# A change to a kernel

A Trainium2 kernel in raw Bass. Each change is traced through the code before it is run; then its result is given, and at the end why.

## The inputs

From the reference program:

~~~python
kernel_name = 'mk_gnn_resnorm_d4_gnn_r32_f1d2d3'
~~~

The reference program's inputs, by name, type and shape:

~~~text
x: float32 [3125, 64]
src: int32 [100000]
dst: int32 [100000]
edge_type_32: int32 [100000]
L0_gnn_W1a: float32 [64, 128]
L0_gnn_b1a: float32 [128]
L0_gnn_W1b: float32 [128, 128]
L0_gnn_b1b: float32 [128]
L0_gnn_W2a: float32 [128, 128]
L0_gnn_b2a: float32 [128]
L0_gnn_W2b: float32 [128, 64]
L0_gnn_b2b: float32 [64]
L1_gnn_relation_emb: float32 [32, 64]
L1_gnn_W: float32 [128, 64]
L2_gnn_W: float32 [64, 64]
L2_gnn_att_src: float32 [64]
L2_gnn_att_dst: float32 [64]
L2_gnn_bias: float32 [64]
L2_gnn_W_ih: float32 [192, 64]
L2_gnn_W_hh: float32 [192, 64]
L2_gnn_b_ih: float32 [192]
L2_gnn_b_hh: float32 [192]
L3_gnn_W0: float32 [3, 64, 128]
L3_gnn_b0: float32 [128]
L3_gnn_W1: float32 [3, 128, 128]
L3_gnn_b1: float32 [128]
L3_gnn_W2: float32 [3, 128, 128]
L3_gnn_b2: float32 [128]
L3_gnn_W3: float32 [3, 128, 64]
L3_gnn_b3: float32 [64]
L3_gnn_ln_g: float32 [3, 128]
L3_gnn_ln_b: float32 [3, 128]
~~~

## The kernel

This version passes the check below. Parts that the changes do not touch are left out, as marked.

~~~python
# ... lines 1 to 3 stand in the diff
from concourse import mybir
F32, F16, BF16 = mybir.dt.float32, mybir.dt.float16, mybir.dt.bfloat16
I32 = mybir.dt.int32
ALU = mybir.AluOpType
ACT = mybir.ActivationFunctionType
AXX = mybir.AxisListType.X
P = 128
N, D, E, NREL = 3125, 64, 100000, 32
NB = -(-N // P)
NPAD = NB * P
NT = -(-E // P)
TG = 4
NG = -(-NT // TG)
TP = NG * TG
RB = -(-NT // P)
LAST = E - (NT - 1) * P
WIN = 16
NWIN = NPAD // WIN
TGA = 2
SLOTS = 5
MAGIC = 12582912.0
NGA = -(-NT // TGA)
ASTEPS = NGA + NWIN - 1
BSTEPS = NG + NB - 1
LO = 2048.0
BIG = 1.0e30
EPS = 1e-5
SLOPE = 0.2
HELD = 3
RG = 44
SB = 4
ROW = D + 1 + NREL
# ... lines 36 to 42 stand in the diff
        self.sem, self.step, self.base = sem, step, 0
    def at(self, i=0):
        return self.base + (i + 1) * self.step
    def close(self, n):
        self.base += n * self.step
class Order:
    def __init__(self, eng, sem):
        self.eng, self.sem, self.n = eng, sem, 0
    def mark(self, ins):
        ins.then_inc(self.sem, 1)
        self.n += 1
        return self.n
    def __call__(self, ins):
        self.eng.wait_ge(self.sem, self.mark(ins))
class Kit:
    def __init__(self, nc, ctx):
        self.nc, self.ctx = nc, ctx
        self.pe, self.dve, self.act, self.pool, self.sp = nc.tensor, nc.vector, nc.scalar, nc.gpsimd, nc.sync
        self.known = {}
        self.V = Order(self.dve, ctx.enter_context(nc.semaphore("vector_order")))
        self.A = Order(self.act, ctx.enter_context(nc.semaphore("scalar_order")))
        self.G = Order(self.pool, ctx.enter_context(nc.semaphore("gpsimd_order")))
        self.stages = [(e, Order(e, ctx.enter_context(nc.semaphore(n + "_stage"))))
                       for e, n in ((self.pe, "tensor"), (self.dve, "vector"), (self.act, "scalar"), (self.pool, "gpsimd"))]
    def sig(self, name, step=1):
        if name not in self.known:
            self.known[name] = Signal(self.ctx.enter_context(self.nc.semaphore(name)), step)
        return self.known[name]
    def meet(self, names):
        engines = [{"pe": self.pe, "dve": self.dve, "act": self.act, "pool": self.pool, "sp": self.sp}[n] for n in names.split()]
        ends = [(o.sem, o.mark(e.drain())) for e, o in self.stages if e in engines]
        for e in engines:
            for sem, n in ends:
                e.wait_ge(sem, n)
# ... lines 77 to 79 left out
    at = [start]
# ... lines 81 to 90 left out
    carve.at = lambda: at[0]
    return carve
def load_row(k, eng, row, least, most):
    return k.nc.values_load_multi_w_load_instructions(
        row, engines=[eng.engine], min_val=least, max_val=most,
        skip_runtime_bounds_check_because="the walk's steps stay in range by how they are counted")[1]
def constants(k, sb, first, cst):
    iota_i = first("iota_i", [P, 512], I32)
    pcol_i = first("pcol_i", [P, 1], I32)
    cst.iota = sb("iota", [P, 256], F32)
    cst.pcol = sb("pcol", [P, 1], F32)
    cst.iota16 = sb("iota16", [P, NB * WIN], F16)
    cst.ident = sb("ident", [P, P], F32)
    cst.ident16 = sb("ident16", [P, P], F16)
    cst.ones = sb("ones", [P, P], F32)
# ... lines 106 to 109 left out
    def on_dve(dve):
# ... lines 111 to 113 left out
        dve.memset(cst.ones[:, :], 1.0)
        k.V(dve.tensor_copy(cst.pcol[:, :], pcol_i[:, :]))
        dve.tensor_scalar(cst.ident[:, :], cst.iota[:, 0:P], cst.pcol[:, :], None, ALU.is_equal)
# ... lines 117 to 119 left out
    k.meet("pe dve act pool sp")
def rank_edges(k, sb, cst, psum, dram, arena, S):
# ... lines 122 to 126 left out
    cols = [first(f"col_{m}", [P, TP], F32) for m in range(3)]
    src_f, dst_f, typ_f = cols
# ... lines 129 to 149 left out
    def on_sp(sp):
        full = (RB - 1) * P
        rest = NT - 1 - full
        for m, (name, _) in enumerate(names):
# ... lines 154 to 164 left out
        V = k.V
# ... lines 166 to 168 left out
    def on_dve(dve):
        V = k.V
# ... lines 171 to 174 left out
        for m, (name, _) in enumerate(names):
# ... lines 176 to 190 left out
        for it in range(len(wide) + 2):
# ... lines 192 to 202 left out
            if it >= 2:
# ... lines 204 to 206 left out
                last = k.V.mark(dve.tensor_tensor(flat[:, c:c + n], mine[:, (it - 1) % 3, 0:n], flat_hot[:, c:c + n], ALU.mult))
        dve.wait_ge(V.sem, last)
# ... lines 209 to 228 left out
        rows = slice(0, NB * SLOTS)
        slot, at = place_f[rows, 0:1], pos_f[rows, 0:NG]
        near, fifth = tile_f[rows, 0:NG], place_f[rows, 4:4 + NG]
# ... lines 232 to 235 left out
        far = float(-(-NT // SLOTS) * SLOTS)
# ... lines 237 to 242 left out
    def on_pe(pe):
        for m in range(3):
            pe.wait_ge(cols_cast.sem, cols_cast.at(m))
            for blk in range(RB):
# ... lines 247 to 249 left out
                pe.transpose(psum[6 + j % 2][:, 0:P], rows_f[:, blk, :], cst.ident[:, :]).then_inc(cols_turned.sem, 1)
# ... lines 251 to 257 left out
    def on_act(act):
        for m in range(3):
            for blk in range(RB):
# ... lines 261 to 263 left out
                act.activation(cols[m][:, blk * P:blk * P + n], psum[6 + j % 2][:, 0:n], ACT.Copy).then_inc(cols_copied.sem, 1)
# ... lines 265 to 286 left out
def schedule(k, sb, scratch, cst, psum, first, tg, n_steps, tag):
# ... lines 288 to 297 left out
    row_made, spread, counted = k.sig("walk_row_made"), k.sig("walk_spread"), k.sig("walk_counted")
    turned, copied, moved = k.sig("walk_turned"), k.sig("walk_copied"), k.sig("walk_moved", 16)
    V = k.V
    def on_dve(dve):
# ... lines 302 to 305 left out
        dve.wait_ge(spread.sem, spread.at())
# ... lines 307 to 311 left out
        dve.wait_ge(turned.sem, turned.at())
# ... lines 313 to 320 left out
    def on_pe(pe):
        pe.wait_ge(row_made.sem, row_made.at())
        pe.matmul(psum[0][:, 0:ng], cst.ones[0:1, :], c_row[0:1, :], start=True, stop=True).then_inc(spread.sem, 1)
        pe.wait_ge(counted.sem, counted.at())
        pe.transpose(psum[0][0:blocks, 0:P], count[:, :], cst.ident[:, :]).then_inc(turned.sem, 1)
# ... lines 326 to 353 left out
def build_adjacency(k, sb, cst, psum, A, S):
# ... lines 355 to 401 left out
        at = turn * (TURN // EACH) + g
# ... lines 403 to 419 left out
    def pe_tiles(pe, g, v, read, last=False):
# ... lines 421 to 425 left out
        ins = pe.matmul(left_v[:, v * LEFT:(v + 1) * LEFT], lanes, tile_hot[0:ROWS, b, 768:NT], start=False, stop=last and v == 1)
# ... lines 427 to 429 left out
        ins = pe.matmul(high_v[:, v * 256:(v + 1) * 256], lanes, tile_hot[0:ROWS, b, 512:768], start=False, stop=last and v == 1)
# ... lines 431 to 455 left out
    def act_part(act, g):
        act.wait_ge(part_made.sem, g + 1)
        act.activation(part[0:ROWS, 1 - g % 2, :], part_v[0:ROWS, :], ACT.Copy).then_inc(part_copied.sem, 1)
    def act_cell(act, at_g, at_j, slot):
        act.activation(cell[:, slot, :], S.cell[:, bass.ds(at_g, TGA)], ACT.Identity, bias=minus_first[:, bass.ds(at_j, 1)]).then_inc(cells_made.sem, 1)
    def act_turn(act, turn, n):
# ... lines 462 to 465 left out
        for i in range(n):
            act.wait_ge(done.sem, i + 1)
            act.activation(A4[:, :, bass.ds(at_j[i], 1), :], psum[i % RING][:, 0:NB * WIN].rearrange("b (a o w) -> b a o w", w=WIN, o=1),
                           ACT.Copy).then_inc(copied.sem, 1)
# ... lines 470 to 531 left out
        ins = pool.tensor_tensor(S.base[:, :], S.base[:, :], beyond[:, :], ALU.add)
# ... lines 533 to 535 left out
def block_sum(pe, A, parts, J, bank, itself=None):
    w = parts.shape[2]
    for a in range(NB):
        ins = pe.matmul(bank[:, 0:w], A[:, a, J * P:(J + 1) * P], parts[:, a, :], start=(a == 0),
                        stop=(a == NB - 1 and itself is None))
    if itself is not None:
        ins = pe.matmul(bank[:, 0:w], itself, parts[:, J, :], start=False, stop=True)
# ... lines 543 to 545 left out
    V = k.V
# ... lines 547 to 556 left out
def layer_norm(k, x, out, work, stat, f, eps=EPS):
    dve, act, V = k.dve, k.act, k.V
    nb = x.shape[1]
# ... lines 560 to 562 left out
    V(dve.tensor_reduce(mean, x, axis=AXX, op=ALU.add))
# ... lines 564 to 568 left out
    V(dve.tensor_reduce(var, work, axis=AXX, op=ALU.add))
# ... lines 570 to 574 left out
def lagged(n, lags):
    for it in range(n + max(lags)):
        for stage, lag in enumerate(lags):
            if 0 <= it - lag < n:
                yield stage, it - lag
def gin_conv(k, sb, cst, psum, A, parts, wa, ba, wb, tag, finish_dve, finish_act):
    w = parts.shape[2] // 2
    hid, out_w = wa.shape[1], wb.shape[1]
    R = 2
    low = sb("low" + tag, [P, R, w], F32)
# ... lines 585 to 588 left out
    turned, zt_made, firsts = k.sig("gin_turned"), k.sig("gin_zt"), k.sig("gin_first")
    mid_made, seconds, outs = k.sig("gin_mid"), k.sig("gin_second"), k.sig("block_out")
    def on_pe(pe):
        for stage, i in lagged(NB, (0, 1, 2, 3)):
# ... lines 593 to 612 left out
        for stage, i in lagged(NB, (0, 1, 2, 3)):
# ... lines 614 to 631 left out
        for stage, i in lagged(NB, (0, 1, 2, 3)):
# ... lines 633 to 645 left out
def layer_gin(k, sb, cst, psum, dram, A, x):
    w1a, w1b = sb("w1a", [D, P], F32), sb("w1b", [P, P], F32)
    w2a, w2b = sb("w2a", [P, P], F32), sb("w2b", [P, D], F32)
    bias = sb("gin_bias", [P, 2], F32)
# ... lines 650 to 715 left out
    dve, V = k.dve, k.V
# ... lines 717 to 739 left out
def hop_tables(k, carve, scratch_at, cst, psum, dram, scores_w, own_parts, h_in):
    rows = carve("table_rows", [P, NB, ROW], F32)
# ... lines 742 to 744 left out
    filled, turned, copied = k.sig("table_filled"), k.sig("nodes_turned"), k.sig("nodes_copied")
    made, evac, out = k.sig("nodes_made"), k.sig("table_evac"), k.sig("table_out", 16)
    parted, lessened = k.sig("table_parted"), k.sig("table_lessened")
    def on_pe(pe):
        for stage, i in lagged(NB, (0, 1)):
# ... lines 750 to 759 left out
        for stage, i in lagged(NB, (0, 1)):
# ... lines 761 to 783 left out
    def on_sp(sp):
        sp.wait_ge(filled.sem, filled.at(NB - 1))
        sp.dma_start(dram["table"].rearrange("(a b) c -> b a c", b=P), rows).then_inc(out.sem, 16)
# ... lines 787 to 798 left out
def hop_edges(k, carve, cst, psum, dram, S, ring, own_parts, acc, hop):
# ... lines 800 to 808 left out
    raw, score = carve("raw_score", [P, SB * TG], F32), carve("score", [P, 2, SB * TG], F32)
    pairs = picked.rearrange("p t m c -> p (t m c)")[:, 0:SB * 2 * P].rearrange("p (s h c) -> p s h c", s=SB, h=2)
    lane = carve("lane", [P, 2, SB, P], F32)
    most, now, fade = carve("step_most", [P, SB], F32), carve("largest_now", [P, 2, SB], F32), carve("fade", [P, 3, SB], F32)
# ... lines 813 to 818 left out
    most_made, rise_made, largest, spread, faded = k.sig("step_most"), k.sig("rise_made"), k.sig("largest_made"), k.sig("largest_spread"), k.sig("fade_made")
    gaps, weighed, summed, added = k.sig("sum_gap"), k.sig("sum_weights"), k.sig("block_summed"), k.sig("block_added")
# ... lines 821 to 823 left out
    lookups, lanes, rows, sums = psum[0:4], psum[4], psum[5], psum[6:8]
    def steps(eng, which, of, b, top):
# ... lines 826 to 828 left out
    def on_pool(pool):
        for g in range(NG):
# ... lines 831 to 838 left out
            if g >= RG:
                pool.wait_ge(summed.sem, summed.at((g - RG + NB - 1) // SB))
            for t in range(tiles[g]):
                j = g * TG + t
                pool.indirect_dma_start(ring[:, j % (RG * TG), :], None, dram["table"],
                                        bass.IndirectOffsetOnAxis(ap=S.dst_i[:, j:j + 1], axis=0)).then_inc(tails[g % 8].sem, 16)
# ... lines 845 to 852 left out
    def on_pe(pe):
        for stage, b in lagged(batches, (3, 0, 2, 1)):
            if stage == 0:
# ... lines 856 to 859 left out
                pe.wait_ge(weighed.sem, weighed.at(b))
# ... lines 861 to 866 left out
                ins.then_inc(summed.sem, 1)
# ... lines 868 to 877 left out
            elif stage == 2:
                pe.wait_ge(largest.sem, largest.at(b * SB + SB - 1))
                if b:
                    pe.wait_ge(gaps.sem, gaps.at(b - 1))
                for s in range(SB):
                    ins = pe.transpose(rows[:, s * P:(s + 1) * P], now[:, b % 2, s:s + 1].to_broadcast([P, P]), cst.ident[:, :])
                ins.then_inc(spread.sem, 1)
# ... lines 885 to 891 left out
    def on_act(act):
        for stage, b in lagged(batches, (5, 4, 3, 0, 2)):
            if stage == 0:
                act.wait_ge(gaps.sem, gaps.at(b))
                act.activation(reach[:, b % 3], reach[:, b % 3], ACT.Exp).then_inc(weighed.sem, 1)
            elif stage == 1:
# ... lines 898 to 900 left out
                act.activation(fade[:, b % 3, :], zero_gap[:, b % 2, :], ACT.Exp, scale=-1.0).then_inc(faded.sem, 1)
            elif stage == 2:
                act.wait_ge(scored.sem, scored.at(b))
                act.wait_ge(hot_made.sem, hot_made.at(b))
                if b >= 3:
                    act.wait_ge(summed.sem, summed.at(b - 3))
                for s in range(SB):
                    for t in range(TG):
                        ins = act.activation(reach[:, b % 3, s, t, :], hot[:, b % 2, s, :, t], ACT.Identity, scale=-FAR,
                                             bias=score[:, b % 2, s * TG + t:s * TG + t + 1])
# ... lines 911 to 918 left out
            elif hop == 0:
                act.wait_ge(own_made.sem, own_made.at(b))
                for s in range(SB):
# ... lines 922 to 924 left out
                    act.activation(counted_out[:, :], hot_t[:, b % 2, s, :], ACT.Copy, accum_out=S.step_count[:, i:i + 1]).then_inc(own_counted.sem, 1)
    def on_dve(dve):
# ... lines 927 to 930 left out
        for stage, b in lagged(batches, (5, 3, 4, 6, 3, 1, 3, 1)):
            if stage == 0:
                dve.wait_ge(spread.sem, spread.at(b))
                dve.wait_ge(paired.sem, paired.at(b))
                dve.tensor_tensor(reach[:, b % 3], reach[:, b % 3],
                                  rows[:, :].rearrange("p (s c) -> p s c", c=P).unsqueeze(2).to_broadcast([P, SB, TG, P]),
                                  ALU.subtract).then_inc(gaps.sem, 1)
            elif stage == 1:
# ... lines 939 to 955 left out
                dve.tensor_reduce(raw[:, :], picked.rearrange("p t m c -> p t (m c)"), axis=AXX, op=ALU.add).then_inc(raws.sem, 1)
# ... lines 957 to 959 left out
                dve.scalar_tensor_tensor(score[:, b % 2, :], raw[:, :], SLOPE, raw[:, :], ALU.mult, ALU.max).then_inc(scored.sem, 1)
            elif stage == 2:
# ... lines 962 to 965 left out
                dve.tensor_reduce(most[:, :], lanes[:, :].rearrange("p (s c) -> p s c", c=P), axis=AXX, op=ALU.max).then_inc(most_made.sem, 1)
                dve.wait_ge(most_made.sem, most_made.at(b))
                if b >= 2:
                    dve.wait_ge(spread.sem, spread.at(b - 2))
                    dve.wait_ge(faded.sem, faded.at(b - 2))
                for s in range(SB):
                    i = b * SB + s
                    before = held[:, bass.ds(at_j[s], 1)]
# ... lines 974 to 976 left out
                    dve.scalar_tensor_tensor(zero_gap[:, b % 2, s:s + 1], before, most[:, s:s + 1], before, ALU.max, ALU.subtract).then_inc(rise_made.sem, 1)
                    dve.wait_ge(rise_made.sem, rise_made.at(i))
                    dve.tensor_copy(before, now[:, b % 2, s:s + 1]).then_inc(largest.sem, 1)
            elif stage == 3:
                at_j = blocks(dve, b)
                dve.wait_ge(summed.sem, summed.at(b))
# ... lines 983 to 1036 left out
    for r in range(8):
        for e in (k.sp, k.dve, k.act, k.pe):
            e.wait_ge(tails[r].sem, tails[r].at(sum(tiles[r::8]) - 1))
# ... lines 1040 to 1047 left out
def attention_hop(k, arena, start, cst, psum, dram, S, scores_w, x, ent, h_in, hop):
# ... lines 1049 to 1051 left out
    at = carve.at()
# ... lines 1053 to 1057 left out
    dve, V = k.dve, k.V
# ... lines 1059 to 1077 left out
    k.meet("pe dve act pool sp")
def layer_attention(k, cst, psum, dram, arena, x, S, keep):
# ... lines 1080 to 1084 left out
    k.meet("pe dve act pool sp")
# ... lines 1086 to 1097 left out
    cst.minus_block = keep("minus_block", [P, NB], F32)
    cst.iota_st = keep("iota_st", [P, P, TG], BF16)
    cst.iota_rel = keep("iota_rel", [P, TG, NREL], BF16)
    cst.block_lane = keep("block_lane", [P, NB], F32)
# ... lines 1102 to 1104 left out
    relation_in, turned, copied, made = k.sig("weights_in", 16), k.sig("nodes_turned"), k.sig("nodes_copied"), k.sig("nodes_made")
    k.meet("pe dve act pool sp")
# ... lines 1107 to 1112 left out
    def on_pe(pe):
        pe.wait_ge(relation_in.sem, relation_in.at(1))
        for m in range(2):
            pe.transpose(psum[m][0:D, 0:D], w_in[:, m, :], cst.ident[0:D, 0:D])
        pe.transpose(psum[2][0:D, 0:NREL], rel_in, cst.ident[0:NREL, 0:NREL]).then_inc(turned.sem, 1)
        for c in range(whole + 1):
            n = min(P, TP - c * P)
            ins = pe.transpose(psum[5 + c // 4][0:n, c % 4 * P:(c % 4 + 1) * P], S.src_f[:, c * P:c * P + n], cst.ident[:, :])
# ... lines 1121 to 1125 left out
    def on_act(act):
        act.wait_ge(turned.sem, turned.at())
        for m in range(2):
            act.activation(w_t[:, m, :], psum[m][0:D, 0:D], ACT.Copy)
        act.activation(rel_t, psum[2][0:D, 0:NREL], ACT.Copy).then_inc(copied.sem, 1)
        act.wait_ge(made.sem, made.at())
        for m in range(2):
            act.activation(scores_w[:, m * NREL:(m + 1) * NREL], psum[3 + m][0:D, 0:NREL], ACT.Copy)
        act.wait_ge(rows_turned.sem, rows_turned.at())
        for c in range(whole + 1):
            n = min(P, TP - c * P)
            ins = act.activation(src_t[0:n, c, :], psum[5 + c // 4][0:n, c % 4 * P:(c % 4 + 1) * P], ACT.Copy, bias=-float(NPAD // 2))
# ... lines 1138 to 1140 left out
        V = k.V
# ... lines 1142 to 1158 left out
    for s in (turned, copied, made):
# ... lines 1160 to 1163 left out
def layer_gat(k, sb, cst, psum, dram, A, x):
    room = lambda st: (lambda name, shape, dt: st.enter_context(k.nc.sbuf_tensor(name, shape, dt)))
    gat = sb("gat", [P, NB, D + 1], F32)
    with ExitStack() as st:
        gat_attention(k, room(st), cst, psum, dram, A, x, gat)
    k.meet("dve act pe sp pool")
    with ExitStack() as st:
        gru_gate(k, room(st), cst, psum, dram, x, gat)
    k.meet("dve act pe sp pool")
def gat_attention(k, sb, cst, psum, dram, A, x, gat):
    w_in = sb("gat_w", [D, D], F32)
    att = sb("gat_att", [P, 2, D], F32)
    xw = sb("gat_xw", [P, NB, D + 1], F32)
    score = sb("gat_score", [P, 3, NB], F32)
    far = sb("gat_far", [P, 1], F32)
    restored = k.sig("adjacency_restored", 16)
    V = k.V
    with ExitStack() as st:
        xt = st.enter_context(k.nc.sbuf_tensor("gat_xt", [D, 2, P], F32))
        prod = st.enter_context(k.nc.sbuf_tensor("gat_prod", [P, NB, D], F32))
        weights = k.sig("weights_in", 16)
        turned, copied, made, kept = k.sig("nodes_turned"), k.sig("nodes_copied"), k.sig("nodes_made"), k.sig("gat_kept")
        def score_act(act):
# ... lines 1187 to 1189 left out
            for i in range(NB):
                act.wait_ge(turned.sem, turned.at(i))
                if i >= 2:
                    act.wait_ge(made.sem, made.at(i - 2))
                act.activation(xt[:, i % 2, :], psum[i % 2][0:D, 0:P], ACT.Copy).then_inc(copied.sem, 1)
        def score_pe(pe):
            for stage, i in lagged(NB, (0, 1)):
                if stage == 0:
                    if i >= 2:
                        pe.wait_ge(copied.sem, copied.at(i - 2))
                    pe.transpose(psum[i % 2][0:D, 0:P], x[:, i, :], cst.ident[:, :]).then_inc(turned.sem, 1)
                else:
                    pe.wait_ge(weights.sem, weights.at(2))
                    pe.wait_ge(copied.sem, copied.at(i))
                    if i >= 2:
                        pe.wait_ge(kept.sem, kept.at(i - 2))
                    pe.matmul(psum[2 + i % 2][:, 0:D], xt[:, i % 2, :], w_in[:, :], start=True, stop=True).then_inc(made.sem, 1)
        def score_dve(dve):
            dve.memset(far[:, :], BIG)
            dve.memset(xw[:, :, D:D + 1], 1.0)
            for i in range(NB):
                dve.wait_ge(made.sem, made.at(i))
                dve.tensor_copy(xw[:, i, 0:D], psum[2 + i % 2][:, 0:D]).then_inc(kept.sem, 1)
            dve.wait_ge(weights.sem, weights.at(2))
            dve.wait_ge(kept.sem, kept.at(NB - 1))
            for m in range(2):
                V(dve.tensor_tensor(prod[:, :, :], xw[:, :, 0:D], att[:, m, :].unsqueeze(1).to_broadcast([P, NB, D]), ALU.mult))
                V(dve.tensor_reduce(score[:, m, :], prod[:, :, :], axis=AXX, op=ALU.add))
        score_act(k.act)
        score_pe(k.pe)
        score_dve(k.dve)
        weights.close(3)
        for s in (turned, copied, made):
            s.close(NB)
# ... lines 1224 to 1365 stand in the diff
    w_in = sb("gru_w_in", [G3 // 2, 2, 2, D], F32)
    w_t = sb("gru_w_t", [D + 1, 2, G3], F32)
    ht = sb("gru_ht", [D + 1, 2, 2, P], F32)
    gate = sb("gru_rz", [P, NB, 2 * D], F32)
    new = sb("gru_new", [P, NB, D], F32)
    h = gat[:, :, 0:D]
    den = cst.stat
    V = k.V
    weights, ones = k.sig("weights_in", 16), k.sig("gru_ones")
    w_turned, w_made = k.sig("gru_w_turned"), k.sig("gru_w_made")
    low_made, bent, h_made = k.sig("elu_low"), k.sig("elu_bent"), k.sig("gru_h")
    turned, copied, made = k.sig("nodes_turned"), k.sig("nodes_copied"), k.sig("nodes_made")
    gated, taken, tanhs = k.sig("gru_gated"), k.sig("gru_taken"), k.sig("gru_tanh")
    def on_sp(sp):
        sp.dma_start(bias[:, :], dram["L2_gnn_bias"].unsqueeze(0).to_broadcast([P, D])).then_inc(weights.sem, 16)
        for m, name in enumerate(("ih", "hh")):
            sp.dma_start(w_in[:, m, :, :], dram["L2_gnn_W_" + name].rearrange("(s q) d -> q s d", s=2)).then_inc(weights.sem, 16)
            sp.dma_start(w_t[D:D + 1, m, :], dram["L2_gnn_b_" + name].unsqueeze(0)).then_inc(weights.sem, 16)
    def on_pe(pe):
        pe.wait_ge(weights.sem, weights.at(4))
        pe.wait_ge(ones.sem, ones.at())
        for m in range(2):
            for s in range(2):
                pe.transpose(psum[2 * m + s][0:D, 0:G3 // 2], w_in[:, m, s, :], cst.ident[0:G3 // 2, 0:G3 // 2]).then_inc(w_turned.sem, 1)
        pe.wait_ge(h_made.sem, h_made.at())
        pe.wait_ge(w_made.sem, w_made.at(3))
        for stage, i in lagged(NB, (0, 1)):
            if stage == 0:
                bank = psum[i % 2]
                if i >= 2:
                    pe.wait_ge(copied.sem, copied.at(i - 2))
                pe.transpose(bank[0:D, 0:P], h[:, i, :], cst.ident[:, :])
                pe.transpose(bank[0:D, P:2 * P], x[:, i, :], cst.ident[:, :]).then_inc(turned.sem, 1)
            else:
                bank = psum[2 + i % 2]
# ... lines 1401 to 1405 left out
                pe.matmul(bank[:, 0:2 * D], hi, w_t[:, 0, 0:2 * D], start=True, stop=False)
                pe.matmul(bank[:, 0:2 * D], xi, w_t[:, 1, 0:2 * D], start=False, stop=True)
                pe.matmul(bank[:, 2 * D:G3], hi, w_t[:, 0, 2 * D:G3], start=True, stop=True)
                pe.matmul(bank[:, G3:4 * D], xi, w_t[:, 1, 2 * D:G3], start=True, stop=True).then_inc(made.sem, 1)
    def on_act(act):
        for m in range(2):
            for s in range(2):
                act.wait_ge(w_turned.sem, w_turned.at(2 * m + s))
                act.activation(w_t[0:D, m, s * G3 // 2:(s + 1) * G3 // 2], psum[2 * m + s][0:D, 0:G3 // 2], ACT.Copy).then_inc(w_made.sem, 1)
        act.wait_ge(low_made.sem, low_made.at())
        act.activation(new[:, :, :], new[:, :, :], ACT.Exp).then_inc(bent.sem, 1)
        for stage, i in lagged(NB, (0, 1)):
            if stage == 0:
                act.wait_ge(turned.sem, turned.at(i))
                if i >= 2:
                    act.wait_ge(made.sem, made.at(i - 2))
                act.activation(ht[0:D, i % 2, :, :], psum[i % 2][0:D, 0:2 * P].rearrange("d (m n) -> d m n", m=2), ACT.Copy).then_inc(copied.sem, 1)
# ... lines 1423 to 1427 left out
    def on_dve(dve):
        dve.memset(ht[D:D + 1, :, :, :], 1.0).then_inc(ones.sem, 1)
        dve.wait_ge(weights.sem, weights.at(4))
        V(dve.tensor_scalar(den[:, 0, :], gat[:, :, D], 1e-30, None, ALU.max))
        V(dve.reciprocal(den[:, 0, :], den[:, 0, :]))
        V(dve.tensor_tensor(h, h, den[:, 0, :].unsqueeze(2).to_broadcast([P, NB, D]), ALU.mult))
        V(dve.tensor_tensor(h, h, bias[:, :].unsqueeze(1).to_broadcast([P, NB, D]), ALU.add))
# ... lines 1435 to 1438 left out
        for i in range(NB):
            bank = psum[2 + i % 2]
            dve.wait_ge(gated.sem, gated.at(i))
            V(dve.tensor_tensor(new[:, i, :], bank[:, G3:4 * D], gate[:, i, 0:D], ALU.mult))
            dve.tensor_tensor(new[:, i, :], new[:, i, :], bank[:, 2 * D:G3], ALU.add).then_inc(taken.sem, 1)
        dve.wait_ge(tanhs.sem, tanhs.at())
        part = gate[:, :, 0:D]
        V(dve.tensor_tensor(part, x[:, :, :], new[:, :, :], ALU.subtract))
# ... lines 1447 to 1454 left out
    for s in (turned, copied, made):
        s.close(NB)
    layer_norm(k, gate[:, :, 0:D], x[:, :, :], new[:, :, :], cst.stat, D)
CHEB_CHUNKS = [(f, min(CW, NB - f)) for f in range(0, NB, CW)]
NC = len(CHEB_CHUNKS)
LAYERS = 3
def layer_cheb(k, sb, cst, psum, dram, A, x_room, x, degree):
    dve, pe, act, sp, V = k.dve, k.pe, k.act, k.sp, k.V
# ... lines 1463 to 1470 left out
    cst.dinv = [root[:, i, :] for i in range(5)]
# ... lines 1472 to 1483 left out
    k.meet("dve act")
# ... lines 1485 to 1489 left out
    act.activation(narrow[0][:, :, 0:D], xs, ACT.Copy).then_inc(x_high.sem, 1)
    dve.wait_ge(x_high.sem, x_high.at())
    dve.tensor_tensor(xs, xs, narrow[0][:, :, 0:D], ALU.subtract).then_inc(x_rest.sem, 1)
    act.wait_ge(x_rest.sem, x_rest.at())
    act.activation(narrow[0][:, :, D:2 * D], xs, ACT.Copy, scale=LO)
    for e in (k.dve, k.act, k.pool):
        e.wait_ge(stored.sem, stored.at())
    k.meet("pe dve act pool sp")
    cheb_convs(k, carver(part_room[1], NB * 2 * D), carver(x_room), cst, psum, dram, A, x, y, narrow, broad, w_now, b_all, gain)
    k.meet("pe dve act pool sp")
# ... lines 1500 to 1503 left out
    cheb_last(k, carver(x_room), cst, psum, A, y, narrow, w_now, b_all)
    k.meet("pe dve act pool sp")
# ... lines 1506 to 1511 left out
    k.meet("pe dve act pool sp")
def gather_chunk(pe, A, parts, cut, chunk, banks, first, last, ready):
    f, n = chunk
    ins = None
    for a in range(first, last):
        ready(a)
        for bank, (c0, c1) in zip(banks, cut):
            ins = pe.matmul(bank[:, 0:n * P], parts[:, a, c0:c1], A[:, a, f * P:(f + n) * P], start=(a == 0), stop=(a == NB - 1))
    return ins
def cheb_convs(k, first_rings, rings, cst, psum, dram, A, x, y, narrow, broad, w_now, b_all, gain):
# ... lines 1522 to 1525 left out
    V = k.V
    w_in, gain_in, w_made = k.sig("weights_in", 16), k.sig("cheb_gain_in", 16), k.sig("cheb_w_made")
    summed, taken, h_turned, turned = k.sig("block_gathered"), k.sig("cheb_taken"), k.sig("nodes_turned"), k.sig("cheb_turned")
    copied, scaled_made, high, rest, low = k.sig("nodes_copied"), k.sig("cheb_scaled"), k.sig("split_high"), k.sig("split_rest"), k.sig("split_low")
# ... lines 1530 to 1564 left out
    def on_pe(pe):
        def turn(q):
# ... lines 1567 to 1583 left out
            ins.then_inc(turned.sem, 1)
# ... lines 1585 to 1601 left out
        for q in range(Q + 1):
            for first, last, behind in ((0, 9, turn), (9, 18, multiply), (18, NB, None)):
                if q < Q:
                    layer, hop, c = turns[q]
                    def ready(a):
                        if c == 0 and a % CW == 0:
                            if hop:
                                pe.wait_ge(low.sem, low.at(half(layer, a // CW)))
                            elif layer:
                                pe.wait_ge(y_low.sem, y_low.at(half(layer - 1, a // CW)))
# ... lines 1612 to 1614 left out
                    if last == NB:
                        ins.then_inc(summed.sem, 1)
                if behind and q:
                    behind(q - 1)
    def on_dve(dve):
        def take(q):
# ... lines 1621 to 1623 left out
            dve.wait_ge(summed.sem, summed.at(q))
# ... lines 1625 to 1633 left out
        def split_sums(q):
# ... lines 1635 to 1637 left out
            dve.wait_ge(turned.sem, turned.at(i))
            if i:
                dve.wait_ge(low.sem, low.at(i - 1))
# ... lines 1641 to 1652 left out
            dve.tensor_tensor(s, s, parts_of(layer, 1)[:, f:f + n, 0:w], ALU.subtract).then_inc(rest.sem, 1)
        def add_up(q):
            layer, hop, c = turns[q]
            f, n = CHEB_CHUNKS[c]
            if hop == 0 and c == 0:
# ... lines 1658 to 1660 left out
                dve.tensor_tensor(w_now[0:width(layer), 0, :], w_now[0:width(layer), 0, :], w_now[0:width(layer), 2, :], ALU.subtract).then_inc(w_made.sem, 1)
# ... lines 1662 to 1668 left out
        def norm(q):
# ... lines 1670 to 1675 left out
            dve.tensor_tensor(v, v, wide(stat(0, f, n), n), ALU.subtract).then_inc(centred.sem, 1)
# ... lines 1677 to 1706 left out
    def on_act(act):
        for s in range(1, Q + 1):
# ... lines 1709 to 1712 left out
            if layer:
                act.wait_ge(summed.sem, summed.at(q))
                act.wait_ge(made.sem, made.at(q - 1))
                act.activation(u1[:, 0:n * P], banks_of(q, layer)[1][:, 0:n * P], ACT.Copy, scale=1.0 / LO).then_inc(lowered.sem, 1)
            if hop == 0:
# ... lines 1718 to 1722 left out
                act.activation(ht_of(layer)[0:w, 0:n * P], psum[5][0:w, 0:n * P], ACT.Copy).then_inc(copied.sem, 1)
                own, s_now = parts_of(layer, 1), split(scaled_of(layer), n)[:, :, 0:w]
                act.wait_ge(scaled_made.sem, scaled_made.at(i))
                act.activation(own[:, f:f + n, 0:w], s_now, ACT.Copy).then_inc(high.sem, 1)
                act.wait_ge(rest.sem, rest.at(i))
                act.activation(own[:, f:f + n, w:2 * w], s_now, ACT.Copy, scale=LO).then_inc(low.sem, 1)
            else:
# ... lines 1730 to 1732 left out
                if c < 2:
                    act.wait_ge(made.sem, made.at(layer * 2 * NC + NC - 1))
                    act.wait_ge(low.sem, low.at(half(layer, NC - 1)))
# ... lines 1736 to 1744 left out
    def bend_act(act, q):
# ... lines 1746 to 1749 left out
        act.activation(work_of(c, n), y[:, f:f + n, :], ACT.Exp).then_inc(bent.sem, 1)
        if layer < LAYERS - 1:
            act.wait_ge(y_scaled.sem, y_scaled.at(i))
            act.activation(broad[0][:, f:f + n, 0:P], work_of(c, n), ACT.Copy).then_inc(y_high.sem, 1)
            act.wait_ge(y_rest.sem, y_rest.at(i))
            act.activation(broad[0][:, f:f + n, P:2 * P], work_of(c, n), ACT.Copy, scale=LO).then_inc(y_low.sem, 1)
    def on_pool(pool):
# ... lines 1757 to 1765 left out
        def scale(q):
# ... lines 1767 to 1769 left out
            if layer < LAYERS - 1:
# ... lines 1771 to 1773 left out
                pool.tensor_tensor(work, work, broad[0][:, f:f + n, 0:P], ALU.subtract).then_inc(y_rest.sem, 1)
# ... lines 1775 to 1796 left out
def cheb_last(k, rings, cst, psum, A, y, parts, w_now, b_all):
# ... lines 1798 to 1803 left out
    V = k.V
    weights, w_made = k.sig("weights_in", 16), k.sig("cheb_w_made")
    turned, copied, made, outs = k.sig("nodes_turned"), k.sig("nodes_copied"), k.sig("nodes_made"), k.sig("block_out")
    high, rest, low = k.sig("split_high"), k.sig("split_rest"), k.sig("split_low")
    summed, taken, u_turned = k.sig("block_gathered"), k.sig("cheb_taken"), k.sig("cheb_turned")
# ... lines 1809 to 1812 left out
        for stage, i in lagged(NB, (0, 1)):
# ... lines 1814 to 1824 left out
        for stage, i in lagged(NB, (0, 1)):
# ... lines 1826 to 1835 left out
    def products_dve(dve):
# ... lines 1837 to 1840 left out
        for i in range(NB):
            bank = psum[4 + i % 2]
# ... lines 1843 to 1859 left out
    def on_pe(pe):
        def turn(q):
# ... lines 1862 to 1924 left out
def build(nc, dram, out):
    with ExitStack() as ctx:
        k = Kit(nc, ctx)
        cst, S = Names(), Names()
        def room(stack):
            return lambda name, shape, dt: stack.enter_context(nc.sbuf_tensor(name, shape, dt))
        sb = room(ctx)
        psum = [ctx.enter_context(nc.psum_tensor(f"bank{i}", [P, 512], F32)) for i in range(8)]
        arena = sb("adjacency", [P, NB * NPAD], F16)
        A = arena[:, :].rearrange("b (a n) -> b a n", a=NB)
        x_room = sb("x_nodes", [P, NB * D * 2], F16)
        x = carver(x_room)("x", [P, NB, D], F32)
        cst.stat = sb("stat", [P, 4, NB], F32)
# ... lines 1938 to 2004 left out
~~~

## The check

Each version is built for the chip and then run in the instruction-level simulator with its race detector on. The run must end, and the outputs must be finite and agree with the reference within bounds. A version can fail by a data race, a semaphore race, a deadlock, NaN or inf, wrong values, a read of memory that it has not written, or a refusal by the build. The simulator fills memory that was never written with NaN and refuses most reads of bytes that still belong to an earlier tile.

## Change 1, to the kernel above

~~~diff
--- before.py
+++ after.py
@@ -1,3 +1,4 @@
+import collections
 import numpy as np
 from contextlib import ExitStack
 import concourse.bass as bass
@@ -36,7 +37,7 @@
 FAR = 2.0 ** 100
 CW = 4
 CHUNKS = -(-NB // CW)
-PEN = 5
+PEN = 3
 G3W = 3 * D
 class Signal:
     def __init__(self, sem, step):
@@ -1224,142 +1225,141 @@
         k.meet("dve act pe pool")
         for e in (k.act, k.pool, k.pe, k.dve):
             e.wait_ge(restored.sem, restored.at())
-    with ExitStack() as st:
-        pen = st.enter_context(k.nc.sbuf_tensor("gat_penalty", [P, PEN, CW * P], F32))
-        low = st.enter_context(k.nc.sbuf_tensor("gat_low", [P, 2, CW * P], F32))
-        penalty, lowest = k.sig("gat_penalty_made"), k.sig("gat_lowest")
-        turned, reduced = k.sig("gat_low_turned"), k.sig("gat_reduced")
-        widths = [min(CW, NB - c * CW) for c in range(CHUNKS)]
-        def low_act(act):
-            for c in range(CHUNKS):
-                w = widths[c] * P
-                for a in range(NB):
-                    i = c * NB + a
-                    if i >= PEN:
-                        act.wait_ge(lowest.sem, lowest.at(i - PEN))
-                    act.activation(pen[:, i % PEN, 0:w], A[:, a, c * CW * P:c * CW * P + w], ACT.Relu, scale=-BIG, bias=far[:, :]).then_inc(penalty.sem, 1)
-        def low_dve(dve):
-            for c in range(CHUNKS):
-                nb, w = widths[c], widths[c] * P
-                run = low[:, c % 2, 0:w]
+    R = 3
+    widths = [min(CW, NB - c * CW) for c in range(CHUNKS)]
+    pen, low = sb("gat_penalty", [P, PEN, CW * P], F32), sb("gat_low", [P, CW * P], F32)
+    rows, small = sb("gat_rows", [P, 2, 2, CW * P], F32), sb("gat_small", [P, 2, CW], F32)
+    near, z = sb("gat_near", [P, 2, CW * P], F32), sb("gat_z", [P, R, CW * P], F32)
+    shallow = sb("gat_shallow", [P, NB], F32)
+    penalty, lowest, turned, reduced = k.sig("gat_penalty_made"), k.sig("gat_lowest"), k.sig("gat_low_turned"), k.sig("gat_reduced")
+    shallow_made, diags, spread, rows_copied = k.sig("gat_shallow_made"), k.sig("gat_diags"), k.sig("gat_spread"), k.sig("gat_rows_copied")
+    exps, larger, weighed, summed, evac = k.sig("gat_exps"), k.sig("gat_larger"), k.sig("gat_weighed"), k.sig("gat_summed"), k.sig("gat_evac")
+    bank = lambda c, m: psum[(c % 2) * CW + m]
+    EARLY = 4
+    def order():
+        for c in range(-1, CHUNKS):
+            for a in range(NB):
+                if c + 1 < CHUNKS:
+                    for b in range(NB):
+                        if b * (NB - EARLY - 1) // NB == a:
+                            yield "low", c + 1, b
+                    if a == NB - EARLY - 1:
+                        yield "turn", c + 1, 0
+                    elif a == NB - EARLY:
+                        yield "least", c + 1, 0
+                    elif a == NB - EARLY + 1:
+                        yield "rows", c + 1, 0
+                if c >= 0:
+                    yield "sum", c, a
+        yield "last", CHUNKS, 0
+    def gat_act(act):
+        act.wait_ge(shallow_made.sem, shallow_made.at())
+        for what, c, a in order():
+            w = widths[min(c, CHUNKS - 1)] * P
+            i = c * NB + a
+            if what == "low":
+                if i >= PEN:
+                    act.wait_ge(lowest.sem, lowest.at(i - PEN))
+                act.activation(pen[:, i % PEN, 0:w], A[:, a, c * CW * P:c * CW * P + w], ACT.Relu, scale=-BIG, bias=far[:, :]).then_inc(penalty.sem, 1)
+            elif what == "rows":
+                act.wait_ge(spread.sem, spread.at(c))
                 if c >= 2:
-                    dve.wait_ge(turned.sem, turned.at(c - 2))
-                for a in range(NB):
-                    i = c * NB + a
-                    dve.wait_ge(penalty.sem, penalty.at(i))
-                    if a == 0:
-                        ins = dve.tensor_scalar(run, pen[:, i % PEN, 0:w], score[:, 0, a:a + 1], None, ALU.subtract)
-                    else:
-                        ins = dve.scalar_tensor_tensor(run, pen[:, i % PEN, 0:w], score[:, 0, a:a + 1], run, ALU.subtract, ALU.min)
-                    ins.then_inc(lowest.sem, 1)
-                    dve.wait_ge(lowest.sem, lowest.at(i))
+                    act.wait_ge(exps.sem, exps.at((c - 1) * NB - 1))
+                for m in range(2):
+                    ins = act.activation(rows[:, c % 2, m, 0:w], bank(c, m)[:, 0:w], ACT.Copy)
+                ins.then_inc(rows_copied.sem, 1)
+            elif what == "sum":
+                r = i % R
+                if i >= R:
+                    act.wait_ge(summed.sem, summed.at(i - R))
+                if i >= 2:
+                    act.wait_ge(larger.sem, larger.at(i - 2))
+                act.wait_ge(rows_copied.sem, rows_copied.at(c))
+                act.activation(near[:, i % 2, 0:w], rows[:, c % 2, 0, 0:w], ACT.Exp, scale=-1.0, bias=score[:, 0, a:a + 1])
+                act.activation(z[:, r, 0:w], rows[:, c % 2, 1, 0:w], ACT.Exp, scale=-1.0, bias=shallow[:, a:a + 1]).then_inc(exps.sem, 1)
+            if what == "last" or (what == "sum" and a == 2 and c):
+                before = c - 1
+                act.wait_ge(summed.sem, summed.at(before * NB + NB - 1))
+                for j in range(widths[before]):
+                    ins = act.activation(gat[:, before * CW + j, :], bank(before, j)[:, 0:D + 1], ACT.Copy)
+                ins.then_inc(evac.sem, 1)
+    def gat_dve(dve):
+        dve.tensor_scalar(shallow[:, :], score[:, 0, :], SLOPE, None, ALU.mult).then_inc(shallow_made.sem, 1)
+        behind = collections.deque()
+        def weigh(c, a):
+            w, i = widths[c] * P, c * NB + a
+            r = i % R
+            dve.wait_ge(exps.sem, exps.at(i))
+            dve.tensor_tensor(z[:, r, 0:w], z[:, r, 0:w], near[:, i % 2, 0:w], ALU.max).then_inc(larger.sem, 1)
+            dve.wait_ge(larger.sem, larger.at(i))
+            dve.scalar_tensor_tensor(z[:, r, 0:w], z[:, r, 0:w], 1.0, A[:, a, c * CW * P:c * CW * P + w], ALU.min, ALU.mult).then_inc(weighed.sem, 1)
+        for what, c, a in order():
+            i = c * NB + a
+            if what == "low":
+                run = low[:, 0:widths[c] * P]
+                if a == 0 and c >= 1:
+                    dve.wait_ge(turned.sem, turned.at(c - 1))
+                dve.wait_ge(penalty.sem, penalty.at(i))
+                if a == 0:
+                    ins = dve.tensor_scalar(run, pen[:, i % PEN, 0:widths[c] * P], score[:, 0, a:a + 1], None, ALU.subtract)
+                else:
+                    dve.wait_ge(lowest.sem, lowest.at(i - 1))
+                    ins = dve.scalar_tensor_tensor(run, pen[:, i % PEN, 0:widths[c] * P], score[:, 0, a:a + 1], run, ALU.subtract, ALU.min)
+                ins.then_inc(lowest.sem, 1)
+            elif what == "least":
+                cols = slice(c * CW, c * CW + widths[c])
+                most, far_part = small[:, 0, 0:widths[c]], small[:, 1, 0:widths[c]]
                 dve.wait_ge(turned.sem, turned.at(c))
-                dve.tensor_reduce(score[:, 2, c * CW:c * CW + nb], psum[c % 2][:, 0:w].rearrange("q (j m) -> q j m", m=P), axis=AXX, op=ALU.min).then_inc(reduced.sem, 1)
-            dve.wait_ge(reduced.sem, reduced.at(CHUNKS - 1))
-            V(dve.tensor_scalar(score[:, 2, :], score[:, 2, :], -1.0, None, ALU.mult))
-        def low_pe(pe):
-            for c in range(CHUNKS):
+                V(dve.tensor_reduce(most, bank(c, CW - 1)[:, 0:widths[c] * P].rearrange("q (j m) -> q j m", m=P), axis=AXX, op=ALU.min))
+                V(dve.tensor_tensor(far_part, score[:, 1, cols], most, ALU.subtract))
+                V(dve.tensor_scalar(far_part, far_part, 0.0, 1.0 - SLOPE, ALU.max, ALU.mult))
+                V(dve.scalar_tensor_tensor(far_part, most, -SLOPE, far_part, ALU.mult, ALU.add))
+                V(dve.tensor_scalar(most, most, -1.0, None, ALU.mult))
+                for m in range(2):
+                    for j in range(widths[c]):
+                        ins = dve.tensor_scalar(pen[:, m, j * P:(j + 1) * P], cst.ident[:, :], small[:, m, j:j + 1], None, ALU.mult)
+                ins.then_inc(diags.sem, 1)
+            elif what == "sum":
+                behind.append((c, a))
+                if len(behind) > 1:
+                    weigh(*behind.popleft())
+            elif what == "last":
+                weigh(*behind.popleft())
+    def gat_pe(pe):
+        behind = collections.deque()
+        def sums(c, a):
+            i = c * NB + a
+            pe.wait_ge(weighed.sem, weighed.at(i))
+            if a == 0 and c >= 2:
+                pe.wait_ge(evac.sem, evac.at(c - 2))
+            for j in range(widths[c]):
+                ins = pe.matmul(bank(c, j)[:, 0:D + 1], z[:, i % R, j * P:(j + 1) * P], xw[:, a, :], start=(a == 0), stop=(a == NB - 1))
+            ins.then_inc(summed.sem, 1)
+        for what, c, a in order():
+            if what == "turn":
                 pe.wait_ge(lowest.sem, lowest.at(c * NB + NB - 1))
                 if c >= 2:
-                    pe.wait_ge(reduced.sem, reduced.at(c - 2))
-                for j in range(widths[c]):
-                    ins = pe.transpose(psum[c % 2][:, j * P:(j + 1) * P], low[:, c % 2, j * P:(j + 1) * P], cst.ident[:, :])
-                ins.then_inc(turned.sem, 1)
-        low_act(k.act)
-        low_dve(k.dve)
-        low_pe(k.pe)
-    k.meet("dve act pe")
-    R = 3
-    minus = sb("gat_minus", [P, NB], F32)
-    rows = sb("gat_rows", [P, 2, 2, CW * P], F32)
-    z = sb("gat_z", [P, R, CW * P], F32)
-    gap = sb("gat_gap", [P, R, CW * P], F32)
-    diag = sb("gat_diag", [P, CW, P], F32)
-    minus_made, diags, spread, rows_copied = k.sig("gat_minus_made"), k.sig("gat_diags"), k.sig("gat_spread"), k.sig("gat_rows_copied")
-    gaps, least, exps = k.sig("gat_gaps"), k.sig("gat_least"), k.sig("gat_exps")
-    weighed, summed, evac = k.sig("gat_weighed"), k.sig("gat_summed"), k.sig("gat_evac")
-    steps = [(c, a) for c in range(CHUNKS) for a in range(NB)]
-    rows_turn = {0: 0} | {c * NB + NB // 2: c + 1 for c in range(CHUNKS - 1)}
-    bank = lambda c, m: psum[(c % 2) * CW + m]
-    def sum_dve(dve):
-        dve.tensor_scalar(minus[:, :], score[:, 0, :], -1.0, None, ALU.mult).then_inc(minus_made.sem, 1)
-        V(dve.tensor_tensor(score[:, 1, :], score[:, 1, :], score[:, 2, :], ALU.add))
-        V(dve.tensor_scalar(score[:, 1, :], score[:, 1, :], 0.0, 1.0 - SLOPE, ALU.max, ALU.mult))
-        for stage, i in lagged(len(steps), (0, 1)):
-            c, a = steps[i]
-            w, r = widths[c] * P, i % R
-            if stage == 0:
-                if i in rows_turn:
-                    d = rows_turn[i]
-                    for m, which in ((0, 2), (1, 1)):
-                        if d or m:
-                            dve.wait_ge(spread.sem, spread.at(2 * d + m - 1))
-                        for j in range(widths[d]):
-                            ins = dve.tensor_scalar(diag[:, j, :], cst.ident[:, :], score[:, which, d * CW + j:d * CW + j + 1], None, ALU.mult)
-                        ins.then_inc(diags.sem, 1)
-            else:
-                if i >= R:
-                    dve.wait_ge(summed.sem, summed.at(i - R))
-                dve.wait_ge(gaps.sem, gaps.at(i))
-                V(dve.scalar_tensor_tensor(z[:, r, 0:w], gap[:, r, 0:w], SLOPE, rows[:, c % 2, 1, 0:w], ALU.mult, ALU.add))
-                dve.tensor_tensor(gap[:, r, 0:w], gap[:, r, 0:w], z[:, r, 0:w], ALU.min).then_inc(least.sem, 1)
-    def sum_act(act):
-        act.wait_ge(minus_made.sem, minus_made.at())
-        for stage, i in lagged(len(steps), (0, 1, 3)):
-            c, a = steps[i]
-            w, r = widths[c] * P, i % R
-            if stage == 0:
-                if i in rows_turn:
-                    d = rows_turn[i]
-                    act.wait_ge(spread.sem, spread.at(2 * d + 1))
-                    if d >= 2:
-                        act.wait_ge(least.sem, least.at((d - 1) * NB - 1))
-                    for m in range(2):
-                        act.activation(rows[:, d % 2, m, 0:widths[d] * P], bank(d, m)[:, 0:widths[d] * P], ACT.Copy).then_inc(rows_copied.sem, 1)
-                if i >= R:
-                    act.wait_ge(exps.sem, exps.at(i - R))
-                    act.wait_ge(weighed.sem, weighed.at(i - R))
-                act.wait_ge(rows_copied.sem, rows_copied.at(2 * c + 1))
-                act.activation(gap[:, r, 0:w], rows[:, c % 2, 0, 0:w], ACT.Relu, bias=minus[:, a:a + 1]).then_inc(gaps.sem, 1)
-            elif stage == 1:
-                act.wait_ge(least.sem, least.at(i))
-                act.activation(gap[:, r, 0:w], gap[:, r, 0:w], ACT.Exp, scale=-1.0).then_inc(exps.sem, 1)
-            elif a == NB - 1:
-                act.wait_ge(summed.sem, summed.at(i))
-                for j in range(widths[c]):
-                    ins = act.activation(gat[:, c * CW + j, :], bank(c, j)[:, 0:D + 1], ACT.Copy)
-                ins.then_inc(evac.sem, 1)
-    def sum_pool(pool):
-        for i, (c, a) in enumerate(steps):
-            w, r = widths[c] * P, i % R
-            pool.wait_ge(exps.sem, exps.at(i))
-            pool.tensor_tensor(z[:, r, 0:w], gap[:, r, 0:w], A[:, a, c * CW * P:c * CW * P + w], ALU.mult).then_inc(weighed.sem, 1)
-    def sum_pe(pe):
-        for stage, i in lagged(len(steps), (0, 3)):
-            c, a = steps[i]
-            r = i % R
-            if stage == 0:
-                if i in rows_turn:
-                    d = rows_turn[i]
-                    for m in range(2):
-                        pe.wait_ge(diags.sem, diags.at(2 * d + m))
-                        if d >= 2:
-                            pe.wait_ge(evac.sem, evac.at(d - 2))
-                        for j in range(widths[d]):
-                            ins = pe.matmul(bank(d, m)[:, j * P:(j + 1) * P], cst.ones[:, :], diag[:, j, :], start=True, stop=True)
-                        ins.then_inc(spread.sem, 1)
-                    pe.wait_ge(rows_copied.sem, rows_copied.at(2 * d + 1))
-            else:
-                pe.wait_ge(weighed.sem, weighed.at(i))
-                if a == 0 and c >= 2:
                     pe.wait_ge(evac.sem, evac.at(c - 2))
                 for j in range(widths[c]):
-                    ins = pe.matmul(bank(c, j)[:, 0:D + 1], z[:, r, j * P:(j + 1) * P], xw[:, a, :], start=(a == 0), stop=(a == NB - 1))
-                ins.then_inc(summed.sem, 1)
-    sum_dve(k.dve)
-    sum_act(k.act)
-    sum_pool(k.pool)
-    sum_pe(k.pe)
+                    ins = pe.transpose(bank(c, CW - 1)[:, j * P:(j + 1) * P], low[:, j * P:(j + 1) * P], cst.ident[:, :])
+                ins.then_inc(turned.sem, 1)
+            elif what == "rows":
+                pe.wait_ge(diags.sem, diags.at(c))
+                for m in range(2):
+                    for j in range(widths[c]):
+                        ins = pe.matmul(bank(c, m)[:, j * P:(j + 1) * P], cst.ones[:, :], pen[:, m, j * P:(j + 1) * P], start=True, stop=True)
+                ins.then_inc(spread.sem, 1)
+            elif what == "sum":
+                behind.append((c, a))
+                if len(behind) > 2:
+                    sums(*behind.popleft())
+            elif what == "last":
+                while behind:
+                    sums(*behind.popleft())
+                pe.wait_ge(rows_copied.sem, rows_copied.at(CHUNKS - 1))
+    gat_act(k.act)
+    gat_dve(k.dve)
+    gat_pe(k.pe)
 def gru_gate(k, sb, cst, psum, dram, x, gat):
     G3 = 3 * D
     bias = sb("gat_bias", [P, D], F32)
~~~

### Trace

1. The hunks in order.
 - Header: `import collections`.
 - `PEN` 5 to 3: the ring of `gat_penalty`.
 - `gat_attention` body: two phases (low, then sum with Pool) become one walk `order()` on ACT, DVE and PE. Buffers are `pen`, `low` (one slot), `rows`, `small`, `near` (2), `z` (R=3) and `shallow`. `minus`, `gap`, `diag`, the Pool multiply and the middle `k.meet("dve act pe")` go. Banks are `psum[(c % 2) * CW + m]`. Signals `shallow_made` and `larger` are new; `minus_made`, `gaps`, `least` go.

2. Walk numbers. NB=25, CHUNKS=7, widths 4 six times, then 1. With EARLY=4, `b * 20 // 25 == a` puts b=0,1 at a=0, b=2 at a=1, and b=24 at a=19. Every low is yielded once. Turn is at a=20, least at 21, rows at 22, each before that a's "sum". At c=-1 only chunk 0's preparation is yielded; at c=6 only sums; then "last" with c=7.

3. Does `pen` hold penalties and diagonals safely? ACT low i waits `lowest.at(i - PEN)`, which is the read of the same slot i%3. Diagonals go into slots 0 and 1 at "least" c. DVE first waits `turned.at(c)`, and PE raised that after `lowest.at(c * NB + NB - 1)`, so all penalty reads are over. The next ACT write to `pen` is low (c+1, 0), after ACT's rows c, which waits `spread.at(c)`, raised by the last matmul reading `pen[:, m, ...]`. The absent diagonal ring is therefore covered by `act.wait_ge(spread.sem, spread.at(c))`.

4. `low`: the a=0 write of chunk c waits `turned.at(c - 1)`; each later a waits `lowest.at(i - 1)`, closing the same-engine RAW that the Trainium skill's VectorE page warns about. `small` is produced through `V(...)` calls. Its next write, at least c+1, follows `turned.at(c+1)`, which PE issues after its own `diags.at(c)` wait, so the scalar reads are finished.

5. Rings in the sum. Step i: ACT waits `summed.at(i - 3)` for z slot i%3 and `larger.at(i - 2)` for near slot i%2. DVE waits `exps.at(i)`, raises larger, waits it, and raises weighed. PE waits `weighed.at(i)`. For i=3, z slot 0 is free after summed(0) and near slot 1 after larger(1). The near Exp carries no increment, but the z Exp behind it does; ACT is a strict FIFO engine. `rows` slot c%2 is read only by ACT itself, and the `exps` wait before overwriting covers the reads of chunk c-2.

6. Banks. Chunk 0 uses 0 to 3, chunk 1 uses 4 to 7. Turn c writes bank(c,3) while sums c-1 use the other parity. For c>=2 PE waits `evac.at(c - 2)` first. DVE's reduce of bank(c,3) ends before diags, so before PE's rows matmuls. ACT's copies of bank(c,0) and bank(c,1) end before exps of chunk c, and sums(c,0) waits weighed, which follows exps. Accumulation flags: one group per bank in the sums, `start=(a == 0)`. The transposes and row matmuls are complete writes, so clearing bank bits loses nothing. No two engines share a bank at one time.

7. Can the three queues lock? PE pops sums(i-2) at sum i; DVE weighs i-1 at sum i. ACT at sum i needs summed(i-3), which PE pops at sum i-1, needing weighed(i-3), which DVE issued at sum i-2, needing exps(i-3). All are earlier.
 - Middle: PE's turn at a=20 has popped sum 17; it waits low 24, issued by DVE at a=19 after weigh 17. ACT's low there follows sum 18, needing summed(15). It holds.
 - Least at 21 needs that turn. PE's rows at 22 has already popped 19, whose weighed DVE raised at sum 20, before least. ACT's rows waits after its sum 21, which needed summed(18).
 - Evacuation of c-1 sits at sum (c,2) and needs summed (c-1,24). PE pops it at sum (c,1), after weighed raised at DVE's sum (c,0). The evac wait at turn c+1, a=20, is later.
 - Last: DVE weighs (6,24), PE drains two, ACT waits summed(174) and copies widths[6]=1. It ends.

8. Arithmetic. `most` is min(pen - s) = -M. `far_part` = d+M, then 0.8·relu(d+M), then +0.2M. Rows are M and 0.2M+0.8·relu(d+M). The weights are exp(s-M) and exp(0.2s-row1). For M+d>0 these are the two leaky branches. For M+d<0 the second is 0.2(s-M), larger than s-M for neighbours, so the max picks right. Neighbours never exceed 1, so `ALU.min` with 1.0 alters only entries where A is 0.

9. Overflow question. If a column has no neighbour (padding nodes 3125 to 3199, if no self loop is placed there), `most` is about 1e30 and M about -1e30; the Exp argument is about +1e30 and the result is +Inf in `near` and `z`. The old Relu kept this finite. The chain goes on: max(inf, inf)=inf, min(inf, 1)=1, times A=0 gives 0. No inf·0 is formed, because min comes before mult. PE reads finite numbers and the outputs stay finite. Whether padding columns are empty is in left-out lines. A strict finiteness test on intermediate writes would object here.

10. Space per partition, in bytes: arena 160000, x 6400, stat 400, printed constants 3108, gat 6500, gat_w 256, att 512, xw 6500, score 300, far 4, making 183980. The new set is 6144+2048+8192+32+4096+6144+100 = 26756. Sum 210736, against about 208 KiB: about 2,100 remain. Unseen resident tensors could matter; the printed ones fit.

11. Operands: `scalar_tensor_tensor` takes fp32 `z` and fp16 `A` from SBUF, both from partition 0. Only `tensor_reduce` reads PSUM on DVE. `shallow` is waited on by ACT. `far`, `score` and `xw` were written before the earlier meet; `A` is covered by `restored`. Pool has no remaining work here.

12. Weighing: no race, cycle or wrong formula is found. The riskiest new access is the diagonals inside `pen`, closed by ACT's `spread.at(c)` wait. The remaining risks are the intermediate Inf of step 9 and the margin of about 2,100 bytes of step 10. The forecast is a pass with moderate confidence.

Verdict before the run: it passes the check (chance of passing: 63 in 100).

### Result

The version produced NaN or inf.

~~~text
NonfiniteError: dt.float32@gat_rows_set:[[2048, 128], [1, 128]]_acted has 9600 nonfinite elements, 58.59375%
~~~

## Trying a fix

Step 9 found it. The 128 columns of `gat_rows` fit only the last chunk; 9600 is 128 partitions times 75 padding columns, 3125 to 3199. `Exp` of about +1e30 is Inf there. Capping `most` before `far_part` keeps both rows consistent and both exponents finite.

~~~diff
--- before.py
+++ after.py
@@ -1312,4 +1312,5 @@
                 dve.wait_ge(turned.sem, turned.at(c))
                 V(dve.tensor_reduce(most, bank(c, CW - 1)[:, 0:widths[c] * P].rearrange("q (j m) -> q j m", m=P), axis=AXX, op=ALU.min))
+                V(dve.tensor_scalar(most, most, 40.0, None, ALU.min))
                 V(dve.tensor_tensor(far_part, score[:, 1, cols], most, ALU.subtract))
                 V(dve.tensor_scalar(far_part, far_part, 0.0, 1.0 - SLOPE, ALU.max, ALU.mult))
~~~

An empty column now gives exponents of at most s + 40 and 0.2(s + 40), finite for ordinary scores. Its masked weights stay 0. A real column with a minimum below 40 is unchanged; one above it keeps its softmax ratios, with smaller weights. No space or signal count changes, since `V` orders the cap. What remains is very large scores, or a fault in the last sums or the gate that the Inf hid. A pass is likely. Chance of passing: 86 in 100.

The patched version passed the check.

The run confirms that the cap removes the nonfinite values and that nothing further fails the check; it was not run on a chip. It cures the fault for the check, and no overlap or part of the change is lost. "No space or signal count changes" holds for the buffers and for the `Signal` objects. The added `V(...)` does raise `vector_order` once more per chunk, seven times in all, and waits for each of those counts itself. The limit of 40.0 also rests on the size of the scores, which the forecast called ordinary without printed proof. The sentence that a real column above the limit keeps its softmax ratios holds only while its weights do not underflow and their sum stays above the `1e-30` clamp in `gru_gate`; scores far below -40 would break it.

## Why change 1 failed

The rule is the check's own: "NaN or inf" fails a version even where the outputs would stay finite. In the passing kernel `ACT.Relu` with `bias=minus[:, a:a + 1]` came before the Exp and made an empty column's gap 0, so the Exp there gave 1.

By the code's arithmetic a chip that yields +Inf is unharmed, because the min with 1.0 precedes the product with a zero of `A`. The Trainium skill's "ScalarE: Activation LUTs" says that exp overflows far positive, but the value for this input was not run on a chip.

On a chip. Only the checker objects to this; by the code and the pages no harm to the result on a chip follows (not run).

The trace in hindsight. Step 9 reached the fault and then discounted it. It wrote that "A strict finiteness test on intermediate writes would object here", yet step 12 called the Inf a remaining risk and forecast a pass. Its figure of about +1e30 for the Exp argument fits `near` alone: the second row is 0.2 of M there, so the argument for `z` is about +2e29, which also overflows.

Step 9 also left open whether the padding columns are empty. Printed code points there: NPAD - N is 75, `gat[:, :, D]` is guarded by `1e-30` in `gru_gate`, and the removed code put `ACT.Relu` before its Exp. The lost Relu and the `BIG` sentinel together made an overflow the leading suspicion.

The byte sum of step 10 recounts to 210736, and the patched version, with the same buffers, built and passed. The ring and queue counts of steps 3 to 7 hold on recount.

To carry over. When a rewrite drops a clamp such as `ACT.Relu` ahead of an Exp, put the sentinel value of an empty or padded column through each new intermediate, and count a nonfinite intermediate as a failure where the check says so, even if a later min and a zero mask hide it.
